# A change to a kernel

A Trainium2 kernel in raw Bass. Each change is traced through the code before it is run; then its result is given, and at the end why.

## The inputs

The reference program's inputs, by name, type and shape:

~~~text
x: float32 [16, 112, 256]
ctx_1024: float32 [16, 375, 256]
mask_Bx1xSxS2_ff1: float32 [16, 1, 112, 375]
g_xattn: float32 [2]
g_ffn: float32 [2]
L0_xattn_Wq: float32 [256, 1024]
L0_xattn_Wk: float32 [256, 1024]
L0_xattn_Wv: float32 [256, 1024]
L0_xattn_Wo: float32 [1024, 256]
L0_xattn_bo: float32 [256]
L0_ffn_w_gate: float32 [768, 256]
L0_ffn_w_up: float32 [768, 256]
L0_ffn_w_down: float32 [256, 768]
L1_xattn_wq_w: float32 [256, 256]
L1_xattn_wq_b: float32 [256]
L1_xattn_wk_w: float32 [256, 256]
L1_xattn_wk_b: float32 [256]
L1_xattn_wv_w: float32 [256, 256]
L1_xattn_wv_b: float32 [256]
L1_xattn_wo_w: float32 [256, 256]
L1_xattn_wo_b: float32 [256]
L1_ffn_norm_weight: float32 [256]
L1_ffn_router_w: float32 [8, 256]
L1_ffn_sw1: float32 [256, 1024]
L1_ffn_sb1: float32 [1024]
L1_ffn_sw2: float32 [1024, 256]
L1_ffn_sb2: float32 [256]
L1_ffn_ew1: float32 [8, 256, 1024]
L1_ffn_eb1: float32 [8, 1024]
L1_ffn_ew2: float32 [8, 1024, 256]
L1_ffn_eb2: float32 [8, 256]
~~~

## The kernel

This version passes the check below. Parts that the changes do not touch are left out, as marked.

~~~python
import concourse.bass as bass
from concourse import mybir
from contextlib import ExitStack
F32 = mybir.dt.float32
F16 = mybir.dt.float16
U32 = mybir.dt.uint32
I32 = mybir.dt.int32
ALU = mybir.AluOpType
ACT = mybir.ActivationFunctionType
AX = mybir.AxisListType
B, S, D, NC = 16, 112, 256, 375
T = B * S
KD = D // 128
NKV, KV = 3, 125
H = 16
DH0, DH1 = 64, 16
# ... lines 17 to 30 left out
NP = H // 2
# ... lines 32 to 35 left out
def wait(eng, sem, n):
    if not (isinstance(n, int) and n <= 0):
        eng.wait_ge(sem, n)
class Chain:
    def __init__(self, eng, sem):
        self.eng, self.sem, self.n = eng, sem, 0
# ... lines 42 to 45 left out
def make_allocators(nc, ctx):
    def sb(name, shape, dt=F32):
        return ctx.enter_context(nc.sbuf_tensor(name, shape, dt))
    def ps(name, shape, dt=F32):
        return ctx.enter_context(nc.psum_tensor(name, shape, dt))
    def sem(name):
        return ctx.enter_context(nc.semaphore(name))
# ... lines 53 to 61 left out
        sb, ps, sem = make_allocators(nc, ctx)
# ... lines 63 to 83 left out
def norm_phase(nc, tag, x_res, ident32, xh, xl, n_out=None, rms_w=None, quant=None):
    with ExitStack() as ctx:
        sb, ps, sem = make_allocators(nc, ctx)
# ... lines 87 to 96 left out
        chain, var_ready, std_ready = sem(f"{tag}_chain"), sem(f"{tag}_var_ready"), sem(f"{tag}_std_ready")
# ... lines 98 to 182 left out
        sb, ps, sem = make_allocators(nc, ctx)
# ... lines 184 to 207 left out
def products(nc, out, pairs):
    n = len(pairs)
    for i, (wh, wl, mh, ml) in enumerate(pairs):
        nc.tensor.matmul(out, wh, mh, start=(i == 0), stop=False)
        nc.tensor.matmul(out, wh, ml, start=False, stop=False)
        last = nc.tensor.matmul(out, wl, mh, start=False, stop=(i == n - 1))
    return last
def attention0_phase(nc, A, x_res, xh, xl, ident32, ident16, tanh_g):
    SC = float(DH0) ** -0.5 / (WS * WS)
    with ExitStack() as ctx:
        sb, ps, sem = make_allocators(nc, ctx)
        wq, wk, wv = (sb(f"a0_{n}", [128, 2, KD, IN0], F16) for n in ("wq", "wk", "wv"))
# ... lines 220 to 227 left out
        bo = sb("a0_bo", [S, D])
        bo_g = sb("a0_bo_g", [S, D])
        gate = sb("a0_gate", [S, 1])
        ctx32 = sb("a0_ctx32", [128, KD, NC])
        ch, cl = sb("a0_ch", [128, KD, NC], F16), sb("a0_cl", [128, KD, NC], F16)
        ks = sb("a0_ks", [128, H, NC], F16)
        qs = sb("a0_qs", [128, H, 2, S], F16)
        vh, vl = sb("a0_vh", [KV, NKV, IN0], F16), sb("a0_vl", [KV, NKV, IN0], F16)
# ... lines 236 to 239 left out
        rsum, rinv = sb("a0_rsum", [S, H]), sb("a0_rinv", [S, H])
        on = sb("a0_on", [S, IN0])
# ... lines 242 to 244 left out
        ps_o = ps("a0_ps_o", [128, 2, 512])
        ps_j = ps("a0_ps_j", [128, 2, 512])
# ... lines 247 to 253 left out
        FIRST = ["K0", "Q0", "K1", "K2", "K3", "K4", "K5"]
        JOBS = [["K6", "V00"], ["K7", "V01"], ["V02", "Q1"], ["V10", "V11", "OT0"], ["V12", "OT1"], ["K0", "Q0"],
                ["K1", "K2"], ["K3", "K4", "K5"]]
        BODY = [n for js in JOBS for n in js]
# ... lines 258 to 303 left out
        def number(b, name):
            if isinstance(b, int) and b < 1:
                if name in NEXTS:
                    return (FIRST.index(name) if b < 0 else
                            len(FIRST) - len(LASTS) + BODY.index(name))
                return len(FIRST) + [n for n in BODY if n not in LASTS].index(name)
            if isinstance(b, int) and b == B:
                return B * len(BODY) + (len(FIRST) - len(LASTS) - (len(BODY) - NEXT)) + LASTS.index(name)
            return b * len(BODY) + (len(FIRST) - len(LASTS) + BODY.index(name))
        def bank_of(b, name):
            if isinstance(b, int):
                return number(b, name) % 2
            return (len(FIRST) - len(LASTS) + BODY.index(name)) % 2
# ... lines 317 to 419 left out
            def evacuate(name, bank, number):
                wait(act, job_done, number + 1)
                if name[0] == "V":
                    c, t = int(name[1]), int(name[2])
                    last = nc.scalar.activation(vh[:, t, c * 512:(c + 1) * 512], ps_j[0:KV, bank, :], ACT.Copy)
                elif name[0] == "K":
                    p = int(name[1])
                    for i in range(2):
                        r = slice(64 * i, 64 * i + 64)
                        last = nc.scalar.activation(ks[r, 2 * p + i, :], ps_j[r, bank, 0:NC], ACT.Copy)
                elif name[0] == "Q":
                    p = int(name[1])
                    for i in range(2):
                        r = slice(64 * i, 64 * i + 64)
                        last = nc.scalar.activation(
                            qs[r, 8 * p + i:8 * p + 8:2, 0, :],
                            ps_j[r, bank, 0:4 * S].rearrange("p (h s) -> p h s", h=4), ACT.Copy)
                else:
                    k = 4 * int(name[2])
                    last = nc.scalar.activation(flat(oth[:, k:k + 4, :]), ps_j[:, bank, 0:4 * S], ACT.Copy)
                last.then_inc(job_hi, 1)
# ... lines 441 to 443 left out
            def body(b, steps):
                for what, arg, off in steps:
                    if what == "S":
                        act.wait_ge(max_ready, b * NP + (arg + 1))
                        wait(act, pl_done, b * NP + (arg - 1))
                        for i in range(2):
                            h = 2 * arg + i
                            nc.scalar.activation(p32[:, arg % 2, i, :], ps_s[0:S, i, 0:NC], ACT.Exp,
                                                 bias=nb[:, arg % 2, i:i + 1], scale=SC,
                                                 accum_out=rsum[:, h:h + 1]).then_inc(exp_done, 1)
                    elif what == "H":
                        act.wait_ge(exp_done, b * H + (2 * arg + 2))
                        wait(act, p_transposed, b * H + 2 * (arg - 3))
                        nc.scalar.activation(ph[:, arg % 4, :, :], p32[:, arg % 2, :, :], ACT.Copy
                                             ).then_inc(ph_done, 1)
                    elif what == "C":
                        act.wait_ge(job_done, number(b, "V12") + 1)
                        split_context(b + 1)
                    elif what == "J":
                        evacuate(arg, bank_of(b, arg), number(b, arg))
            batches(act, "act", body)
        @block.gpsimd
        def _(pool):
# ... lines 467 to 472 left out
            with pool.Fori(0, B) as b:
                xb = x_res[:, bass.ds(b, 1), :].rearrange("p a d -> p (a d)")
# ... lines 475 to 479 left out
        def _(dve):
# ... lines 481 to 487 left out
            def evacuate(name, bank, number, dup_wait):
                wait(dve, job_hi, number + 1)
                if name[0] == "V":
                    c, t = int(name[1]), int(name[2])
                    cc = slice(c * 512, (c + 1) * 512)
                    last = nc.vector.tensor_tensor(vl[:, t, cc], ps_j[0:KV, bank, :], vh[:, t, cc], ALU.subtract)
                elif name[0] == "K":
                    p = int(name[1])
                    for i in range(2):
                        r, o = slice(64 * i, 64 * i + 64), slice(64 - 64 * i, 128 - 64 * i)
                        last = nc.vector.tensor_tensor(ks[o, 2 * p + i, :], ps_j[r, bank, 0:NC],
                                                       ks[r, 2 * p + i, :], ALU.subtract)
                elif name[0] == "Q":
                    p = int(name[1])
                    for i in range(2):
                        r = slice(64 * i, 64 * i + 64)
                        hh = slice(8 * p + i, 8 * p + 8, 2)
                        last = nc.vector.tensor_tensor(
# ... lines 506 to 509 left out
                    for i in range(2):
                        r, o = slice(64 * i, 64 * i + 64), slice(64 - 64 * i, 128 - 64 * i)
                        hh = slice(8 * p + i, 8 * p + 8, 2)
                        last = nc.vector.tensor_copy(qs[o, hh, :, :], qs[r, hh, :, :])
                else:
                    k = 4 * int(name[2])
                    last = nc.vector.tensor_tensor(flat(otl[:, k:k + 4, :]), ps_j[:, bank, 0:4 * S],
# ... lines 517 to 523 left out
            n0 = link.n
            def body(b, steps):
                c = 0
                def chained(instruction):
                    nonlocal c
                    c += 1
                    instruction.then_inc(chain, 1)
                    dve.wait_ge(chain, b * (NP + 2) + (n0 + c - (0 if isinstance(b, int) and b == 0 else 1)))
                for what, arg, off in steps:
                    bb = b + off
# ... lines 534 to 552 left out
                    elif what == "O":
                        hh = slice(8 * arg, 8 * arg + 8)
# ... lines 555 to 563 left out
                    elif what == "W":
                        xb = x_res[:, bass.ds(bb, 1), :].rearrange("p a d -> p (a d)")
# ... lines 566 to 569 left out
def feed_forward0_phase(nc, A, x_res, xh, xl, sx, ident32, tanh_g):
    with ExitStack() as ctx:
        sb, ps, sem = make_allocators(nc, ctx)
# ... lines 573 to 588 left out
        NJ = 2 * OC0
# ... lines 590 to 592 left out
        def _(pe):
            def group(g):
                for j in range(NJ):
                    w, o = (wup, wgt)[j // OC0], j % OC0
                    wait(pe, copied, g * NJ + (j - 5))
                    mm = products(nc, pj[:, j % 6, 0:GW], [
# ... lines 599 to 604 left out
            for t in range(B):
# ... lines 606 to 610 left out
                mm = products(nc, po[0:S, t % 2, 0:D], [
# ... lines 612 to 661 left out
        def add_down(dve, g, gate):
            for t in range(g * TG, (g + 1) * TG):
                dve.wait_ge(down_done, t + 1)
                nc.vector.scalar_tensor_tensor(out=x_res[:, t, :], in0=po[0:S, t % 2, 0:D], scalar=gate[:],
                                               in1=x_res[:, t, :], op0=ALU.mult, op1=ALU.add).then_inc(x_done, 1)
        @block.vector
        def _(dve):
# ... lines 669 to 673 left out
            with dve.Fori(0, NG) as g:
                for i, src in enumerate((U, G)):
                    dve.wait_ge(copied, g * NJ + (i + 1) * OC0)
# ... lines 677 to 729 left out
def quantise_weights(nc, A, wup, wgt, wdn, ident32):
    NU, ND = OC0 * D, KD * FF0
    NW = 2 * NU + ND
    with ExitStack() as ctx:
        sb, ps, sem = make_allocators(nc, ctx)
# ... lines 735 to 738 left out
        w_in, chain, ready, transposed, hi_done, lo_done = (sem(f"qw_{n}") for n in (
# ... lines 740 to 757 left out
        def _(dve):
            link = Chain(dve, chain)
            blocks = lambda a: a[:].rearrange("p (n b) -> p n b", b=QBLK)
            spread = lambda a: a[:].unsqueeze(2).to_broadcast([128, NW // QBLK, QBLK])
# ... lines 762 to 764 left out
            link(nc.vector.reciprocal(binv[:], bscale[:]))
# ... lines 766 to 769 left out
            for n, (dst, k, c0, srcs) in enumerate(groups):
                dve.wait_ge(hi_done, n + 1)
                cc = slice(c0, c0 + 128 * len(srcs))
                nc.vector.scalar_tensor_tensor(out=dst[:, 1, k, cc], in0=tp[:, n % 4, 0:128 * len(srcs)], scalar=WS,
                                               in1=dst[:, 0, k, cc], op0=ALU.mult, op1=ALU.subtract
                                               ).then_inc(lo_done, 1)
        @block.tensor
        def _(pe):
            pe.wait_ge(ready, 1)
            for n, (dst, k, c0, srcs) in enumerate(groups):
                if n >= 4:
                    pe.wait_ge(lo_done, n - 3)
                for i, s in enumerate(srcs):
                    mm = nc.tensor.transpose(tp[:, n % 4, i * 128:(i + 1) * 128], q[:, s:s + 128], ident32[:])
                mm.then_inc(transposed, 1)
        @block.scalar
        def _(act):
            for n, (dst, k, c0, srcs) in enumerate(groups):
                act.wait_ge(transposed, n + 1)
                nc.scalar.activation(dst[:, 0, k, c0:c0 + 128 * len(srcs)], tp[:, n % 4, 0:128 * len(srcs)],
                                     ACT.Copy, scale=WS).then_inc(hi_done, 1)
def attention1_phase(nc, A, x_res, xh, xl, ident32, ident16, tanh_g):
# ... lines 792 to 797 stand in the diff
        split_phase(nc, "a1w", [
            (A[f"L1_xattn_{n}_w"].rearrange("(k p) n -> p k n", p=128), flat(w[:, 0]), flat(w[:, 1]))
            for n, w in (("wk", wk), ("wq", wq), ("wv", wv), ("wo", wo))], KD * D)
        maskt = sb("a1_mask", [S, B, NC])
        bias_in = sb("a1_bias_in", [128, 3, KD])
        bias = sb("a1_bias", [128, 3, KD])
        bo, bo_g = sb("a1_bo", [S, D]), sb("a1_bo_g", [S, D])
        gate = sb("a1_gate", [S, 1])
        own = sb("a1_own", [128, HG], F16)
        ctx32 = sb("a1_ctx32", [128, KD, NC])
        ch, cl = sb("a1_ch", [128, KD, NC], F16), sb("a1_cl", [128, KD, NC], F16)
        kh, kl = sb("a1_kh", [128, KD, NC], F16), sb("a1_kl", [128, KD, NC], F16)
        q2 = sb("a1_q2", [128, KD, 2, S], F16)
        qm = sb("a1_qm", [128, H, 2, S], F16)
        vh, vl = sb("a1_vh", [KV, NKV, D], F16), sb("a1_vl", [KV, NKV, D], F16)
# ... lines 813 to 816 left out
        pt = sb("a1_pt", [KV, 4, 2, NKV, 128], F16)
        mx, nb = sb("a1_mx", [S, 2, 2]), sb("a1_nb", [S, 2, 2])
        rsum, rinv = sb("a1_rsum", [S, B * H]), sb("a1_rinv", [S, H])
        on = sb("a1_on", [S, D])
        oth, otl = sb("a1_oth", [128, KD, S], F16), sb("a1_otl", [128, KD, S], F16)
        ps_s = ps("a1_ps_s", [128, 2, 512])
        ps_t = ps("a1_ps_t", [128, 2, 1024], F16)
        ps_o = ps("a1_ps_o", [128, 512])
        ps_w = ps("a1_ps_w", [128, 512])
# ... lines 826 to 886 stand in the diff
        block = ctx.enter_context(nc.Block())
        @block.sync
        def _(sp):
            sp.dma_start(ctx32[:], A["ctxT"][:, :, 0:NC].rearrange("k p n -> p k n")).then_inc(ctx_in, 16)
            sp.dma_start(bias_in[:], A["L1_qkv_bT"]).then_inc(small_in, 16)
            sp.dma_start(bo[:], A["L1_xattn_wo_b"].partition_broadcast(S)).then_inc(small_in, 16)
            sp.dma_start(maskt[:], A["mask"].rearrange("b s n -> s b n")).then_inc(mask_in, 16)
            with sp.Fori(1, B) as b:
                sp.wait_ge(ctx_lo, b)
                sp.dma_start(ctx32[:], A["ctxT"][:, :, bass.ds(b * NC, NC)].rearrange("k p n -> p k n")
                             ).then_inc(ctx_in, 16)
        @block.tensor
        def _(pe):
# ... lines 900 to 908 stand in the diff
                         ch[:, k, :], cl[:, k, :]) for k in range(KD)])
                elif name[0] == "Q":
                    last = products(nc, ps_j[:, bank, 0:S], [
                        (wq[:, 0, k, i * 128:(i + 1) * 128], wq[:, 1, k, i * 128:(i + 1) * 128],
                         xh[:, k, bass.ds(b_next * S, S)], xl[:, k, bass.ds(b_next * S, S)]) for k in range(KD)])
                else:
                    for k in range(KD):
# ... lines 916 to 936 stand in the diff
                            for n, (part, keys) in enumerate(((0, kh), (0, kl), (1, kh))):
# ... lines 938 to 945 stand in the diff
                                for t in range(NKV):
                                    c = (part * NKV + t) * S
                                    mm = nc.tensor.transpose(ps_t[0:KV, i, c:c + S],
# ... lines 949 to 979 stand in the diff
            walk(pe, "pe", body)
        @block.scalar
        def _(act):
            wait(act, small_in, 32)
            nc.scalar.mul(bias[:], bias_in[:], WS).then_inc(bias_ready, 1)
            wait(act, bias_ready, 1)
            def split_context(b):
                wait(act, ctx_in, 16 * b + 16)
                nc.scalar.activation(ch[:], ctx32[:], ACT.Copy).then_inc(ctx_hi, 1)
            def evacuate(name, bank, number, copies=None):
# ... lines 990 to 996 stand in the diff
                elif name[0] == "Q":
                    if copies is not None:
                        wait(act, qm_ready, copies)
                    nc.scalar.activation(q2[:, i, 0, :], ps_j[:, bank, 0:S], ACT.Identity, bias=bias[:, 0, i:i + 1]
                                         ).then_inc(job_hi, 1)
                else:
                    for k in range(KD):
                        last = nc.scalar.activation(oth[:, k, :], ps_j[:, bank, k * S:(k + 1) * S], ACT.Identity,
                                                    bias=bias[:, 2, k:k + 1])
# ... lines 1006 to 1042 stand in the diff
            nc.gpsimd.memset(pt[:], 0.0).then_inc(pt_zeroed, 1)
            nc.gpsimd.memset(own[:], 1.0).then_inc(own_made, 1)
            wait(pool, own_made, 1)
            nc.gpsimd.affine_select(out=own[:], in_=own[:], compare_op=ALU.is_ge, fill=0.0, base=0,
                                    pattern=[[-DH1, HG]], channel_multiplier=1).then_inc(own_made, 1)
            wait(pool, own_made, 2)
            nc.gpsimd.affine_select(out=own[:], in_=own[:], compare_op=ALU.is_ge, fill=0.0, base=DH1 - 1,
                                    pattern=[[DH1, HG]], channel_multiplier=-1).then_inc(own_made, 1)
            wait(pool, own_made, 3)
            def own_rows(g, number):
                wait(pool, job_lo, number + 1)
                nc.gpsimd.tensor_tensor(
# ... lines 1055 to 1080 stand in the diff
                nc.vector.tensor_tensor(cl[:], ctx32[:], ch[:], ALU.subtract).then_inc(ctx_lo, 1)
            def low(out, src, b, hi):
                return nc.vector.scalar_tensor_tensor(out=out, in0=src, scalar=b, in1=hi, op0=ALU.add,
                                                      op1=ALU.subtract)
            def evacuate(name, bank, number):
# ... lines 1086 to 1092 stand in the diff
                    last = low(q2[:, i, 1, :], ps_j[:, bank, 0:S], bias[:, 0, i:i + 1], q2[:, i, 0, :])
                else:
                    for k in range(KD):
                        last = low(otl[:, k, :], ps_j[:, bank, k * S:(k + 1) * S], bias[:, 2, k:k + 1], oth[:, k, :])
# ... lines 1097 to 1141 stand in the diff
                                scalar=-3.0e38, op0=ALU.add, op1=ALU.max, accum_out=mx[:, arg % 2, i:i + 1])
# ... lines 1143 to 1166 stand in the diff
def router_phase(nc, A, xh, xl, own_gate, slot_idx, tile_expert, tile_b1, wT, b2, xg, ident32, tanh_g):
    with ExitStack() as ctx:
        sb, ps, sem = make_allocators(nc, ctx)
        rw = sb("r_w", [128, 2, KD, E], F16)
        split_phase(nc, "rw", [(A["router_wT"], flat(rw[:, 0]), flat(rw[:, 1]))], KD * E)
# ... lines 1172 to 1183 left out
        before = sb("r_before", [S, 128], F16)
        ones = sb("r_ones", [S, 128], F16)
        sums = sb("r_sums", [128, 2, B, E])
        count = sb("r_count", [128, B, E])
# ... lines 1188 to 1198 left out
        names = ("b1_in", "b2_in", "logits", "exp_done", "chain", "consts", "both_ready", "ranked", "wts_ready",
                 "ones_set", "transposed", "wT_hi", "b2_hi", "split_done", "z_set", "cleared")
        (b1_in, b2_in, logits, exp_done, chain, consts, both_ready, ranked, wts_ready, ones_set, transposed,
         wT_hi, b2_hi, split_done, z_set, cleared) = (sem(f"r_{n}") for n in names)
        block = ctx.enter_context(nc.Block())
        @block.sync
        def _(sp):
# ... lines 1206 to 1208 left out
            sp.dma_start(xg.rearrange("(p r) d -> p r d", p=128),
                         zeros[:].unsqueeze(1).to_broadcast([128, MAXT, D])).then_inc(cleared, 16)
# ... lines 1211 to 1226 left out
        def _(pe):
            for t in range(B):
                tt = slice(t * S, (t + 1) * S)
                mm = products(nc, pr[0:S, t * E:(t + 1) * E], [
                    (xh[:, k, tt], xl[:, k, tt], rw[:, 0, k, :], rw[:, 1, k, :]) for k in range(KD)])
            mm.then_inc(logits, 1)
            pe.wait_ge(consts, 1)
            pe.wait_ge(both_ready, 1)
            for i, m in enumerate((before, ones)):
                mm = nc.tensor.matmul(pc[:, i, 0:B * E], m[:], both[:].rearrange("p t e -> p (t e)"),
                                      start=True, stop=True)
            mm.then_inc(ranked, 1)
            pe.wait_ge(wts_ready, 1)
            for t in range(B):
                mm = nc.tensor.transpose(pT[0:E, t // 4, (t % 4) * S:(t % 4 + 1) * S], wts[:, t, :],
                                         ident32[0:S, 0:S])
            mm.then_inc(transposed, 1)
        @block.scalar
        def _(act):
            act.wait_ge(logits, 1)
            nc.scalar.activation(ex[:], pr[0:S, 0:B * E].rearrange("p (t e) -> p t e", t=B), ACT.Exp,
                                 scale=-1.0 / WS).then_inc(exp_done, 1)
            act.wait_ge(b2_in, 16)
            nc.scalar.activation(b2[:, 0], b2_32[:], ACT.Copy, scale=WS).then_inc(b2_hi, 1)
            act.wait_ge(consts, 1)
            act.wait_ge(transposed, 1)
            nc.scalar.activation(wT[0:E, 0].rearrange("p (g t) s -> p g (t s)", g=4), pT[0:E, :, 0:4 * S],
                                 ACT.Copy).then_inc(wT_hi, 1)
        @block.vector
        def _(dve):
            link = Chain(dve, chain)
            dve.wait_ge(exp_done, 1)
# ... lines 1259 to 1316 left out
            for j in range(HC1):
                last = nc.vector.tensor_tensor(bsel[:, :, j, :], reach[:],
# ... lines 1319 to 1329 left out
def shared_expert_phase(nc, A, x_res, xh, xl, norm, wh, wl, wT, b2, slot_idx, xg, tanh_g):
    LAG, RING = 3, 4
# ... lines 1332 to 1334 left out
    with ExitStack() as ctx:
        sb, ps, sem = make_allocators(nc, ctx)
# ... lines 1337 to 1340 left out
        hh, hl = sb("s_hh", [128, RING, GW], F16), sb("s_hl", [128, RING, GW], F16)
# ... lines 1342 to 1443 left out
        def _(pe):
# ... lines 1445 to 1447 left out
            def second(g, j):
# ... lines 1449 to 1455 left out
                for i in range(TG):
                    ii, r = slice(i * S, (i + 1) * S), j % RING
                    for part, (a, b) in enumerate(((hh, w2h), (hh, w2l), (hl, w2h))):
                        mm = nc.tensor.matmul(p2[0:S, i, 0:D], a[:, r, ii], b[:, j, :], start=False,
# ... lines 1460 to 1477 left out
def routed_experts_phase(nc, x_res, wh, wl, own_gate, slot_idx, tile_expert, tile_b1, xg, yg, out, ident32):
    RT = 4
    with ExitStack() as ctx:
        sb, ps, sem = make_allocators(nc, ctx)
# ... lines 1482 to 1484 left out
        hh, hl = sb("e_hh", [128, 2, FF1], F16), sb("e_hl", [128, 2, FF1], F16)
# ... lines 1486 to 1514 left out
            def body(i, par):
                if given(i, 0, MAXT - 2):
                    load(i + 1, 1 - par)
# ... lines 1518 to 1566 left out
            def body(i, par):
                if given(i, 0, MAXT - 2):
                    split_x(i + 1, 1 - par)
                if given(i, 0, MAXT - 1):
                    for c in range(2):
                        n = i * 2 + c
                        act.wait_ge(biased, n + 1)
                        wait(act, h_lo, n - 1)
                        nc.scalar.activation(h32[:, c, :], hb[:, c, :], ACT.Relu, scale=1.0 / WS
                                             ).then_inc(relu_done, 1)
                        act.wait_ge(relu_done, n + 1)
                        wait(act, down_done, i - 1)
                        nc.scalar.activation(hh[:, par, c * 512:(c + 1) * 512], h32[:, c, :], ACT.Copy
                                             ).then_inc(h_hi, 1)
# ... lines 1581 to 1625 left out
            def body(i, par):
                if given(i, 1, MAXT):
                    pool.wait_ge(y_ready, i)
                    nc.gpsimd.dma_start(yg[bass.ds((i - 1) * 128, 128), :], y[:, 1 - par, :]
                                        ).then_inc(y_outs[1 - par], 16)
# ... lines 1631 to 1639 left out
def moe_phase(nc, A, x_res, xh, xl, ident32, tanh_g, xg, yg, out):
    with ExitStack() as ctx:
        sb, ps, sem = make_allocators(nc, ctx)
# ... lines 1643 to 1648 left out
        with ExitStack() as c2:
            norm = c2.enter_context(nc.sbuf_tensor("norm", [S, B, D], F32))
            with ExitStack() as c3:
                rms_w = c3.enter_context(nc.sbuf_tensor("rms_w", [S, D], F32))
                w_in = c3.enter_context(nc.semaphore("rms_in"))
# ... lines 1654 to 1664 left out
        sb, ps, sem = make_allocators(nc, ctx)
        x_res = sb("x_res", [S, B, D])
        ident32, ident16 = sb("ident32", [128, 128]), sb("ident16", [128, 128], F16)
        gates, tanh_g = sb("gates", [128, 4]), sb("tanh_g", [128, 4])
# ... lines 1669 to 1727 left out
~~~

## The check

Each version is built for the chip and then run in the instruction-level simulator with its race detector on. The run must end, and the outputs must be finite and agree with the reference within bounds. A version can fail by a data race, a semaphore race, a deadlock, NaN or inf, wrong values, a read of memory that it has not written, or a refusal by the build. The simulator fills memory that was never written with NaN and refuses most reads of bytes that still belong to an earlier tile.

## Change 1, to the kernel above

~~~diff
--- before.py
+++ after.py
@@ -792,6 +792,7 @@
     SC = float(DH1) ** -0.5 / (WS * WS)
     FILL = -1.0e9 / SC
     HG = 8
+    HD = HG * DH1
     with ExitStack() as ctx:
         sb, ps, sem = make_allocators(nc, ctx)
         wq, wk, wv, wo = (sb(f"a1_{n}", [128, 2, KD, D], F16) for n in ("wq", "wk", "wv", "wo"))
@@ -826,61 +827,53 @@
         ps_j = ps("a1_ps_j", [128, 2, 512])
         names = ("small_in", "mask_in", "ctx_in", "pt_zeroed", "own_made", "ctx_hi", "ctx_lo", "scored", "masked",
                  "max_ready", "exp_done", "ph_done", "pl_done", "p_transposed", "pt0_ready", "pt1_ready", "pv_done",
-                 "job_done", "job_hi", "job_lo", "qm_ready", "o_ready", "wo_done", "x_done", "chain", "bias_ready")
+                 "job_done", "job_hi", "job_lo", "qm_ready", "o_ready", "wo_done", "x_done", "chain", "bias_ready", "bo_scaled", "bo_added")
         (small_in, mask_in, ctx_in, pt_zeroed, own_made, ctx_hi, ctx_lo, scored, masked, max_ready, exp_done,
          ph_done, pl_done, p_transposed, pt0_ready, pt1_ready, pv_done, job_done, job_hi, job_lo, qm_ready,
-         o_ready, wo_done, x_done, chain, bias_ready) = (sem(f"a1_{n}") for n in names)
-        def steps(engine, first, last):
+         o_ready, wo_done, x_done, chain, bias_ready, bo_scaled, bo_added) = (sem(f"a1_{n}") for n in names)
+        FIRST = ["K0", "Q0"]
+        JOBS = [["K1"], ["Q1"], ["V0"], ["V1"], ["Q0"], ["OT"], ["K0"], []]
+        BODY = [n for js in JOBS for n in js]
+        def order(engine, b):
+            first, last, drain = b == 0, b == B - 1, b == B
             out = []
             for p in range(NP):
-                lag2 = [("T", p - 2) if p >= 2 else ("T'", NP + p - 2)] if p >= 2 or not first else []
-                lag3 = [("P", p - 3) if p >= 3 else ("P'", NP + p - 3)] if p >= 3 or not first else []
-                if engine == "act":
-                    out += lag2
-                out.append(("S", p))
+                j = [("J", n, 0) for n in JOBS[p]
+                     if not (first and n == "OT") and not (last and n in FIRST) and (not drain or n == "OT")]
+                lag2 = ([("T", p - 2, 0)] if p >= 2 and not drain else [("T", NP + p - 2, -1)] if p < 2 and not first
+                        else [])
+                lag3 = ([("P", p - 3, 0)] if p >= 3 and not drain else [("P", NP + p - 3, -1)] if p < 3 and not first
+                        else [])
+                scores = [] if drain else [("S", p, 0)]
+                context = [("C", None, 0)] if not last and not drain else []
                 if engine == "pe":
-                    out += lag2
-                if p == 3 and not first:
-                    out.append(("J", "OT"))
-                if p == 4 and not last:
-                    out += [("J", "K0"), ("J", "Q0")]
-                out += lag3
-                if p == 2:
-                    if not first:
-                        out.append(("O'", None))
-                    out += [("J", "V0"), ("J", "V1"), ("J", "V2")]
-                    if not last:
-                        out.append(("C", None))
-                if p == 3 and not first:
-                    out.append(("W'", None))
-                if p == 7 and not last:
-                    out += [("J", "K1"), ("J", "Q1")]
-                if engine == "act":
-                    out.append(("H", p))
-                if engine == "dve":
-                    out[out.index(("S", p))] = ("S", p, lag2)
+                    out += scores + lag2 + j + lag3 + ([("W", None, -1)] if p == 6 and not first else [])
+                elif engine == "act":
+                    out += lag2 + j + scores + [("H", p, 0)] * len(scores) + (context if p == 3 else [])
+                elif engine == "pool":
+                    out += scores + j
+                else:
+                    out += [("O", 1, -1)] * (p == 3 and not first) + [("O", 0, 0)] * (p == 7 and not drain)
+                    out += [("W", None, -1)] * (p == 7 and not first)
+                    out += [("S", p, 0, lag2)] if scores else lag2
+                    out += j + (context if p == 4 else [])
             return out
-        TAIL = [("P'", 5), ("T'", 6), ("P'", 6), ("T'", 7), ("P'", 7), ("O'", None), ("J", "OT"), ("W'", None)]
-        FIRST = ["K0", "Q0", "K1", "Q1"]
-        jobs = [a for w, a in steps("pe", False, False) if w == "J"]
-        NJ = len(jobs)
-        jobs0 = [a for w, a in steps("pe", True, False) if w == "J"]
-        N0 = len(FIRST) + len(jobs0)
-        jobs_last = [a for w, a in steps("pe", False, True) if w == "J"]
-        def job_number(b, kind, name):
-            if kind == "first":
-                return len(FIRST) + jobs0.index(name)
-            if kind == "tail":
-                return N0 + (B - 2) * NJ + len(jobs_last)
-            return b * NJ + (N0 - NJ + (jobs_last if kind == "last" else jobs).index(name))
-        def bank_of(kind, name):
-            return job_number(0 if kind == "mid" else B - 1, kind, name) % 2
+        def number(b, name):
+            if isinstance(b, int) and b < 0:
+                return FIRST.index(name)
+            if isinstance(b, int) and b == 0:
+                return len(FIRST) + [n for n in BODY if n != "OT"].index(name)
+            if isinstance(b, int) and b == B:
+                return B * len(BODY) - 1
+            return b * len(BODY) + (len(FIRST) - 1 + BODY.index(name))
+        def bank_of(name):
+            return BODY.index(name) % 2
         def walk(eng, engine, body):
-            body(0, "first", steps(engine, True, False))
+            body(0, order(engine, 0))
             with eng.Fori(1, B - 1) as b:
-                body(b, "mid", steps(engine, False, False))
-            body(B - 1, "last", steps(engine, False, True))
-            body(B, "tail", TAIL)
+                body(b, order(engine, 1))
+            body(B - 1, order(engine, B - 1))
+            body(B, order(engine, B))
         def copy_probabilities(copy, h, i):
             return copy(pt[:, h % 4, :, :, 0:S].rearrange("p a t s -> p (a t) s"),
                         ps_t[0:KV, i, 0:2 * NKV * S].rearrange("p (a s) -> p a s", a=2 * NKV))
@@ -900,9 +893,11 @@
             def project(name, bank, b_next):
                 i = int(name[1]) if name != "OT" else 0
                 if name[0] == "V":
-                    last = products(nc, ps_j[0:KV, bank, 0:D], [
-                        (ch[:, k, i * KV:(i + 1) * KV], cl[:, k, i * KV:(i + 1) * KV], wv[:, 0, k, :], wv[:, 1, k, :])
-                        for k in range(KD)])
+                    hc = slice(i * HD, (i + 1) * HD)
+                    for t in range(NKV):
+                        kt = slice(t * KV, (t + 1) * KV)
+                        last = products(nc, ps_j[0:KV, bank, t * HD:(t + 1) * HD], [
+                            (ch[:, k, kt], cl[:, k, kt], wv[:, 0, k, hc], wv[:, 1, k, hc]) for k in range(KD)])
                 elif name[0] == "K":
                     last = products(nc, ps_j[:, bank, 0:NC], [
                         (wk[:, 0, k, i * 128:(i + 1) * 128], wk[:, 1, k, i * 128:(i + 1) * 128],
@@ -916,21 +911,17 @@
                         last = nc.tensor.transpose(ps_j[:, bank, k * S:(k + 1) * S], on[:, k * 128:(k + 1) * 128],
                                                    ident32[0:S, 0:S])
                 last.then_inc(job_done, 1)
-            wait(pe, ctx_lo, 1)
+            pe.wait_ge(ctx_lo, 1)
             for n, name in enumerate(FIRST):
-                if n >= 2:
-                    wait(pe, job_lo, n - 1)
-                project(name, n % 2, 0)
-            def body(b, kind, order):
-                for what, arg in order:
-                    bb = b - 1 if "'" in what else b
+                wait(pe, job_lo, n)
+                project(name, bank_of(name), 0)
+            def body(b, steps):
+                for what, arg, off in steps:
+                    bb = b + off
                     if what == "S":
                         if arg % 4 == 0:
-                            wait(pe, qm_ready, b * 2 + (1 + arg // 4))
-                            if kind == "first":
-                                wait(pe, job_lo, 1 + 2 * (arg // 4))
-                            elif arg == 0:
-                                wait(pe, job_lo, b * NJ + (N0 - NJ))
+                            pe.wait_ge(qm_ready, b * 2 + (1 + arg // 4))
+                            pe.wait_ge(job_lo, (number(b - 1, "K0") if arg == 0 else number(b, "K1")) + 1)
                         for i in range(2):
                             h = 2 * arg + i
                             wait(pe, masked, b * NP + arg)
@@ -938,8 +929,8 @@
                                 last = nc.tensor.matmul(ps_s[0:S, i, 0:NC], qm[:, h, part, :], keys[:, h // HG, :],
                                                         start=(n == 0), stop=(n == 2))
                             last.then_inc(scored, 1)
-                    elif what[0] == "T":
-                        wait(pe, pl_done, bb * NP + (arg + 1))
+                    elif what == "T":
+                        pe.wait_ge(pl_done, bb * NP + (arg + 1))
                         for i in range(2):
                             wait(pe, (pt0_ready, pt1_ready)[i], bb * NP + arg)
                             for part, src in enumerate((ph, pl)):
@@ -949,31 +940,31 @@
                                                              src[:, arg % 4, i, t * KV:(t + 1) * KV],
                                                              ident16[0:S, 0:S])
                             mm.then_inc(p_transposed, 1)
-                    elif what[0] == "P":
+                    elif what == "P":
                         if arg == 0:
-                            wait(pe, job_lo, job_number(b, kind, "V2") + 1)
-                            if kind != "first":
-                                wait(pe, o_ready, b)
+                            pe.wait_ge(job_lo, number(b, "V0") + 1)
+                            wait(pe, o_ready, b * 2 - 1)
+                        if arg == 4:
+                            pe.wait_ge(job_lo, number(b, "V1") + 1)
+                            wait(pe, x_done, b)
                         for i in range(2):
                             h = 2 * arg + i
-                            wait(pe, (pt0_ready, pt1_ready)[i], bb * NP + (arg + 1))
+                            pe.wait_ge((pt0_ready, pt1_ready)[i], bb * NP + (arg + 1))
                             hc = slice(h * DH1, (h + 1) * DH1)
-                            mm = products(nc, ps_o[:, hc], [
+                            c = h % HG * DH1
+                            mm = products(nc, (ps_o, ps_w)[h // HG][:, c:c + DH1], [
                                 (pt[:, h % 4, 0, t, :], pt[:, h % 4, 1, t, :], vh[:, t, hc], vl[:, t, hc])
                                 for t in range(NKV)])
                             mm.then_inc(pv_done, 1)
                     elif what == "J":
-                        n = job_number(b, kind, arg)
-                        wait(pe, job_lo, n - 1)
+                        wait(pe, job_lo, number(b, arg) - (0 if isinstance(b, int) or arg == BODY[0] else 1))
                         if arg == "K0":
-                            wait(pe, ctx_lo, b + 2)
+                            pe.wait_ge(ctx_lo, b + 2)
                         if arg == "OT":
-                            wait(pe, o_ready, b)
-                        project(arg, bank_of(kind, arg), b + 1)
-                    elif what[0] == "W":
-                        wait(pe, job_lo, job_number(b, kind, "OT") + 1)
-                        if kind != "first":
-                            wait(pe, x_done, b - 1)
+                            pe.wait_ge(o_ready, b * 2)
+                        project(arg, bank_of(arg), b + (1 if arg == "Q0" else 0))
+                    elif what == "W":
+                        pe.wait_ge(job_lo, number(b, "OT") + 1)
                         mm = products(nc, ps_w[0:S, 0:D], [
                             (oth[:, k, :], otl[:, k, :], wo[:, 0, k, :], wo[:, 1, k, :]) for k in range(KD)])
                         mm.then_inc(wo_done, 1)
@@ -990,7 +981,9 @@
                 wait(act, job_done, number + 1)
                 i = int(name[1]) if name != "OT" else 0
                 if name[0] == "V":
-                    nc.scalar.activation(vh[:, i, :], ps_j[0:KV, bank, 0:D], ACT.Copy).then_inc(job_hi, 1)
+                    nc.scalar.activation(vh[:, :, i * HD:(i + 1) * HD],
+                                         ps_j[0:KV, bank, 0:NKV * HD].rearrange("p (t n) -> p t n", t=NKV), ACT.Copy
+                                         ).then_inc(job_hi, 1)
                 elif name[0] == "K":
                     nc.scalar.activation(kh[:, i, :], ps_j[:, bank, 0:NC], ACT.Identity, bias=bias[:, 1, i:i + 1]
                                          ).then_inc(job_hi, 1)
@@ -1006,37 +999,34 @@
                     last.then_inc(job_hi, 1)
             split_context(0)
             for n, name in enumerate(FIRST):
-                evacuate(name, n % 2, n)
-            def body(b, kind, order):
-                for what, arg in order:
-                    bb = b - 1 if "'" in what else b
+                evacuate(name, bank_of(name), n)
+            def body(b, steps):
+                for what, arg, off in steps:
+                    bb = b + off
                     if what == "S":
-                        wait(act, max_ready, b * NP + (arg + 1))
-                        if not (kind == "first" and arg < 2):
-                            wait(act, pl_done, b * NP + (arg - 1))
+                        act.wait_ge(max_ready, b * NP + (arg + 1))
+                        wait(act, pl_done, b * NP + (arg - 1))
                         for i in range(2):
                             h = 2 * arg + i
                             nc.scalar.activation(p32[:, arg % 2, i, :], s2[:, arg % 2, i, :], ACT.Exp,
                                                  bias=nb[:, arg % 2, i:i + 1], scale=SC,
                                                  accum_out=rsum[:, bass.ds(b * H + h, 1)]).then_inc(exp_done, 1)
                     elif what == "H":
-                        wait(act, exp_done, b * H + (2 * arg + 2))
-                        if not (kind == "first" and arg < 4):
-                            wait(act, p_transposed, b * H + 2 * (arg - 3))
+                        act.wait_ge(exp_done, b * H + (2 * arg + 2))
+                        wait(act, p_transposed, b * H + 2 * (arg - 3))
                         nc.scalar.activation(ph[:, arg % 4, :, :], p32[:, arg % 2, :, :], ACT.Copy
                                              ).then_inc(ph_done, 1)
-                    elif what[0] == "T":
+                    elif what == "T":
                         h = 2 * arg + 1
-                        wait(act, p_transposed, bb * H + (h + 1))
-                        if not (kind == "first" and h < 4):
-                            wait(act, pv_done, bb * H + (h - 3))
+                        act.wait_ge(p_transposed, bb * H + (h + 1))
+                        wait(act, pv_done, bb * H + (h - 3))
                         copy_probabilities(nc.scalar.copy, h, 1).then_inc(pt1_ready, 1)
                     elif what == "C":
-                        wait(act, job_done, job_number(b, kind, "V2") + 1)
+                        act.wait_ge(job_done, number(b, "V1") + 1)
                         split_context(b + 1)
                     elif what == "J":
-                        evacuate(arg, bank_of(kind, arg), job_number(b, kind, arg),
-                                 b * 2 + (1 + (arg == "Q1")) if arg[0] == "Q" else None)
+                        evacuate(arg, bank_of(arg), number(b, arg),
+                                 b * 2 + (1 if arg == "Q0" else 0) if arg[0] == "Q" else None)
             walk(act, "act", body)
         @block.gpsimd
         def _(pool):
@@ -1055,26 +1045,27 @@
                     qm[:, g * HG:(g + 1) * HG, :, :].rearrange("p h a s -> p h (a s)"),
                     q2[:, g, :, :].rearrange("p a s -> p (a s)").unsqueeze(1).to_broadcast([128, HG, 2 * S]),
                     own[:].unsqueeze(2).to_broadcast([128, HG, 2 * S]), ALU.mult).then_inc(qm_ready, 1)
-            own_rows(0, 1)
-            own_rows(1, 3)
-            def body(b, kind, order):
-                for what, arg in order:
+            own_rows(0, FIRST.index("Q0"))
+            pool.wait_ge(bo_scaled, 1)
+            with pool.Fori(0, B) as b:
+                xb = x_res[:, bass.ds(b, 1), :].rearrange("p a d -> p (a d)")
+                nc.gpsimd.tensor_tensor(xb, xb, bo_g[:], ALU.add).then_inc(bo_added, 1)
+            def body(b, steps):
+                for what, arg, off in steps:
                     if what == "S":
-                        wait(pool, ph_done, b * NP + (arg + 1))
-                        if not (kind == "first" and arg < 4):
-                            wait(pool, p_transposed, b * H + 2 * (arg - 3))
+                        pool.wait_ge(ph_done, b * NP + (arg + 1))
+                        wait(pool, p_transposed, b * H + 2 * (arg - 3))
                         nc.gpsimd.tensor_tensor(pl[:, arg % 4, :, :], p32[:, arg % 2, :, :], ph[:, arg % 4, :, :],
                                                 ALU.subtract).then_inc(pl_done, 1)
                     elif arg in ("Q0", "Q1"):
-                        g = int(arg[1])
-                        wait(pool, scored, b * H + HG * (g + 1))
-                        own_rows(g, job_number(b, kind, arg))
+                        wait(pool, scored, b * H + (HG if arg == "Q0" else 0))
+                        own_rows(int(arg[1]), number(b, arg))
             walk(pool, "pool", body)
         @block.vector
         def _(dve):
             link = Chain(dve, chain)
             wait(dve, bias_ready, 1)
-            nc.vector.tensor_scalar(bo_g[:], bo[:], tanh_g[0:S, 1:2], None, ALU.mult)
+            nc.vector.tensor_scalar(bo_g[:], bo[:], tanh_g[0:S, 1:2], None, ALU.mult).then_inc(bo_scaled, 1)
             link(nc.vector.tensor_scalar(gate[:], tanh_g[0:S, 1:2], 1.0 / (WS * WS), None, ALU.mult))
             def split_context(b):
                 wait(dve, ctx_hi, b + 1)
@@ -1086,7 +1077,10 @@
                 wait(dve, job_hi, number + 1)
                 i = int(name[1]) if name != "OT" else 0
                 if name[0] == "V":
-                    last = nc.vector.tensor_tensor(vl[:, i, :], ps_j[0:KV, bank, 0:D], vh[:, i, :], ALU.subtract)
+                    hc = slice(i * HD, (i + 1) * HD)
+                    last = nc.vector.tensor_tensor(
+                        vl[:, :, hc], ps_j[0:KV, bank, 0:NKV * HD].rearrange("p (t n) -> p t n", t=NKV),
+                        vh[:, :, hc], ALU.subtract)
                 elif name[0] == "K":
                     last = low(kl[:, i, :], ps_j[:, bank, 0:NC], bias[:, 1, i:i + 1], kh[:, i, :])
                 elif name[0] == "Q":
@@ -1097,45 +1091,36 @@
                 last.then_inc(job_lo, 1)
             split_context(0)
             for n, name in enumerate(FIRST):
-                evacuate(name, n % 2, n)
+                evacuate(name, bank_of(name), n)
             wait(dve, pt_zeroed, 1)
+            dve.wait_ge(bo_added, B)
             wait(dve, mask_in, 16)
             n0 = link.n
-            def count(order):
-                return sum({"S": 2, "O'": 1, "W'": 1}.get(step[0], 0) for step in order)
-            per = count(steps("dve", False, False))
-            c_first = count(steps("dve", True, False))
-            def body(b, kind, order):
+            per = 2 * NP + 2
+            def body(b, steps):
                 c = 0
                 def chained(instruction):
                     nonlocal c
                     c += 1
                     instruction.then_inc(chain, 1)
-                    if kind == "first":
-                        wait(dve, chain, n0 + c)
-                    elif kind == "tail":
-                        wait(dve, chain, n0 + c_first + (B - 2) * per + per + c)
-                    else:
-                        wait(dve, chain, b * per + (n0 + c_first - per + c))
-                def first_probabilities(what, arg):
-                    bb = b - 1 if "'" in what else b
+                    dve.wait_ge(chain, b * per + (n0 + c - (0 if isinstance(b, int) and b == 0 else 1)))
+                def first_probabilities(arg, off):
                     h = 2 * arg
-                    wait(dve, p_transposed, bb * H + (h + 1))
-                    if not (kind == "first" and h < 4):
-                        wait(dve, pv_done, bb * H + (h - 3))
+                    dve.wait_ge(p_transposed, (b + off) * H + (h + 1))
+                    wait(dve, pv_done, (b + off) * H + (h - 3))
                     copy_probabilities(nc.vector.tensor_copy, h, 0).then_inc(pt0_ready, 1)
-                for what, arg, *between in order:
+                for what, arg, off, *between in steps:
+                    bb = b + off
                     if what == "S":
-                        wait(dve, scored, b * H + (2 * arg + 2))
+                        dve.wait_ge(scored, b * H + (2 * arg + 2))
                         mb = maskt[:, bass.ds(b, 1), :].to_broadcast([S, 2, NC])
                         ins = nc.vector.tensor_tensor(s1[:], ps_s[0:S, :, 0:NC], mb, ALU.mult)
                         ins.then_inc(masked, 1)
-                        wait(dve, masked, b * NP + (arg + 1))
+                        dve.wait_ge(masked, b * NP + (arg + 1))
                         chained(nc.vector.tensor_scalar(fill[:], s1[:], 0.0, FILL, ALU.is_equal, ALU.mult))
-                        if not (kind == "first" and arg < 2):
-                            wait(dve, exp_done, b * H + 2 * (arg - 1))
-                        for step in between[0]:
-                            first_probabilities(*step)
+                        wait(dve, exp_done, b * H + 2 * (arg - 1))
+                        for _, pair, distance in between[0]:
+                            first_probabilities(pair, distance)
                         for i in range(2):
                             ins = nc.vector.tensor_tensor_reduce(
                                 out=s2[:, arg % 2, i, :], in0=s1[:, i, :], in1=fill[:, i, :], scale=1.0,
@@ -1143,24 +1128,24 @@
                         chained(ins)
                         nc.vector.tensor_scalar(nb[:, arg % 2, :], mx[:, arg % 2, :], -SC, None, ALU.mult
                                                 ).then_inc(max_ready, 1)
-                    elif what[0] == "T":
-                        first_probabilities(what, arg)
+                    elif what == "T":
+                        first_probabilities(arg, off)
                     elif what == "C":
                         split_context(b + 1)
-                    elif what == "O'":
-                        wait(dve, exp_done, b * H)
-                        chained(nc.vector.reciprocal(rinv[:], rsum[:, bass.ds((b - 1) * H, H)]))
-                        wait(dve, pv_done, b * H)
+                    elif what == "O":
+                        hh = slice(arg * HG, (arg + 1) * HG)
+                        dve.wait_ge(exp_done, bb * H + HG * (arg + 1))
+                        chained(nc.vector.reciprocal(rinv[:, hh], rsum[:, bass.ds(bb * H + arg * HG, HG)]))
+                        dve.wait_ge(pv_done, bb * H + HG * (arg + 1))
                         nc.vector.tensor_tensor(
-                            on[:].rearrange("p (h d) -> p h d", h=H),
-                            ps_o[0:S, 0:D].rearrange("p (h d) -> p h d", h=H),
-                            rinv[:].unsqueeze(2).to_broadcast([S, H, DH1]), ALU.mult).then_inc(o_ready, 1)
+                            on[:, arg * HD:(arg + 1) * HD].rearrange("p (h d) -> p h d", h=HG),
+                            (ps_o, ps_w)[arg][0:S, 0:HD].rearrange("p (h d) -> p h d", h=HG),
+                            rinv[:, hh].unsqueeze(2).to_broadcast([S, HG, DH1]), ALU.mult).then_inc(o_ready, 1)
                     elif what == "J":
-                        evacuate(arg, bank_of(kind, arg), job_number(b, kind, arg))
-                    elif what == "W'":
-                        xb = x_res[:, bass.ds(b - 1, 1), :].rearrange("p a d -> p (a d)")
-                        chained(nc.vector.tensor_tensor(xb, xb, bo_g[:], ALU.add))
-                        wait(dve, wo_done, b)
+                        evacuate(arg, bank_of(arg), number(b, arg))
+                    elif what == "W":
+                        xb = x_res[:, bass.ds(bb, 1), :].rearrange("p a d -> p (a d)")
+                        dve.wait_ge(wo_done, b)
                         nc.vector.scalar_tensor_tensor(out=xb, in0=ps_w[0:S, 0:D], scalar=gate[:], in1=xb,
                                                        op0=ALU.mult, op1=ALU.add).then_inc(x_done, 1)
             walk(dve, "dve", body)
~~~

### Trace

1. Hunks in order.
 - `HD = HG * DH1` is 128.
 - Semaphores `bo_scaled` and `bo_added` are new. `steps`, `TAIL` and `job_number` give way to `FIRST`, `JOBS`, `order`, `number`, `bank_of`, `walk`.
 - PE: a V job now makes one half of the columns for all three key tiles (`ps_j` bank, 384 columns). The waits in S, T, P, J and W are rewritten. P splits between `ps_o` and `ps_w`.
 - ACT: the V evacuation is 3-D into `vh`; the waits are renumbered; C sits at p=3.
 - Pool: it adds `bo_g` into `x_res` over all b. `own_rows` is renumbered.
 - DVE: it waits on `bo_added`; O is split into halves; W loses its bias add; the chain count is `2 * NP + 2`.

2. Semaphores first. `bo_scaled` is raised by the DVE write of `bo_g`, and Pool has `pool.wait_ge(bo_scaled, 1)` before reading it. Pool raises `bo_added` 16 times and DVE has `dve.wait_ge(bo_added, B)` before any W. Does Pool wait on something behind DVE's wait? `own_rows(0, 1)` needs `job_lo` 2, which the DVE loop over `FIRST` raises before that wait. No cycle there. Pool operands are SBUF only.

3. V job: `ps_j[0:KV, bank, t * HD:(t + 1) * HD]` reaches column 384, inside one bank of 512 fp32. The three groups run one after another. The Trainium skill's PSUM page says a first matmul clears bits, not data, over the bank, and each group here is finished before the next opens, so the earlier columns keep their data.

4. P: heads 0-7 go to `ps_o`, 8-15 to `ps_w`. Does W overwrite unread sums in `ps_w`? Pairs 4-6 and 7 of batch b-1 end at PE p=2 of b; O(1) reads at DVE p=3; OT waits `o_ready, b * 2`, which is O(1) of b-1 (the order of increments is O0(0)=1, O1(0)=2, O0(1)=3). W at p=6 waits for OT's `job_lo`. Then P(4) at p=7 waits `x_done` b, which DVE's W raises after reading. The reuse is closed. `ps_o`: P(0) waits `o_ready` 2b-1, which is O0(b-1). Closed too.

5. `qm` and `q2`: `qm_ready` runs Q0 initial=1, Q1(0)=2, Q0(0)=3. Scores wait 2b+1 and 2b+2, which match. ACT's `copies` are 2b+1 for Q0 and 2b for Q1, the last readers of each `q2` half. Pool's rewrite of `qm` waits `scored` at b*16+8 for Q0 and b*16 for Q1, after the heads concerned. Good.

6. Chain: a full batch has 16 from S and two from O, 18 = `per`. At b=0, O(1) is absent, giving 17, and later batches use `- 1`: at b=1 the first value is 18+n0+1-1 = n0+18. Consistent.

7. Job numbering, first trips. `BODY` = K1, Q1, V0, V1, Q0, OT, K0, seven names. `FIRST` gives jobs 0 and 1. At b=0 OT is filtered: K1=2, Q1=3, V0=4, V1=5, Q0=6, K0=7. At b=1, `b * len(BODY) + (len(FIRST) - 1 + BODY.index(name))`: K1=8, Q1=9, V0=10, V1=11, Q0=12, OT=13, K0=14. At b=2 K1=15. These match the issue order. `bank_of` gives K1 and the previous K0 both bank 0, and `arg == BODY[0]` makes K1 wait for the full count, so that pair is covered.

8. Middle trip, b=7: K1=50, K0=56, next K1=57. The other jobs wait `number - 1`, which frees the bank used two jobs back. Fine.

9. Last trip, b=15. `order(engine, 15)` has `last` true, so `not (last and n in FIRST)` drops Q0 and K0. The jobs issued are K1, Q1, V0, V1, OT. Is the numbering adjusted for the dropped Q0, which stands before OT in `BODY`? `number` has cases for b<0, b==0 and b==B only. For b=15 the general line gives K1=106, Q1=107, V0=108, V1=109, OT=105+1+5=111.

10. Counting `job_lo` by hand: 2 from `FIRST`, 6 from b=0, 7*14=98 from b=1..14, so 106; then K1, Q1, V0, V1 bring it to 110. OT at b=15 is truly job 110.

11. PE at that step: `wait(pe, job_lo, number(b, arg) - (0 if isinstance(b, int) or arg == BODY[0] else 1))`. b is the integer 15, so it waits for 111-0 = 111. Only 110 evacuations can have happened, and `evacuate` on DVE is the only printed source of `job_lo`. The next increment is the evacuation of this same OT, which waits for ACT's `job_hi`, and that stands behind a `job_done` that PE has not issued.

12. Is there another route to 111? ACT's evacuation of OT waits `job_done` 112, but `job_done` is 110 at that point, so ACT stops in p=5 as well. DVE's waits `job_hi` 112. Even past PE's wait, ACT's 112 would need the drain's OT. The drain formula `B * len(BODY) - 1` is 111, the same number as OT at 15. Total jobs are 2+6+98+5+1=112, so 111 is right for the drain and one too high for OT at b=15.

13. Other early exposures: `kh[:, 0, :]` is rewritten by K0 at p=6, whose `job_done` follows PE's scores of pairs 0-3; the Trainium skill's TensorE page says matmuls complete in program order, so those reads are over. `vh` halves: V1 at p=3 follows P(7) of the prior batch at p=2; V0's half was last read at p=6 of that batch. `ctx32` and `ch`: ACT's C waits for V1, whose completion follows K1, and K0 waits `ctx_lo` b+2. No earlier fault is seen.

14. Forecast: batches 0 to 14 run cleanly on the printed lines, then in batch 15 PE waits for `job_lo` 111 with 110 as its ceiling. This holds on every schedule, so a hang is expected.

Verdict before the run: it deadlocks (chance of passing: 3 in 100).

### Result

The version deadlocked.

~~~text
DeadlockException: Deadlock detected!
simulate(): machine quiescent with 11 timeline(s) still parked — deadlock:
  Core 0: DVE waits for ACT, ACT waits for PE, PE waits for DVE.
  The program has branches, so an instruction said to be still to come may never run.
  Core 0: DVE is stuck at I-7195 (TensorScalarPtr, kernel.py:1074): a1_job_hi (Sem205) is 110 and must be >= 112. ACT I-6497 (Activation, kernel.py:997) would add 1, but comes 1 instruction after I-6496, where ACT is stuck; 1 more instruction would add to it.
  Core 0: ACT is stuck at I-6496 (Activation, kernel.py:997): a1_job_done (Sem204) is 110 and must be >= 112. PE I-5854 (Matmult, kernel.py:911) would add 1, but comes 2 instructions after I-5852, where PE is stuck; 1 more instruction would add to it.
  Core 0: PE is stuck at I-5852 (EventSemaphore, just before kernel.py:911): a1_job_lo (Sem206) is 110 and must be >= 111. DVE I-7196 (TensorScalarPtr, kernel.py:1074) would add 1, but comes 1 instruction after I-7195, w
~~~

## Trying a fix

Steps 9 to 12 found it: PE's `a1_job_lo` 110 against 111, and the 112 awaited by ACT on `a1_job_done` and DVE on `a1_job_hi`, come from `number(15, "OT")` counting the dropped `Q0`. `number` needs a last-batch case; every engine uses it. The message is cut.

~~~diff
--- before.py
+++ after.py
@@ -866,4 +866,6 @@
             if isinstance(b, int) and b == B:
                 return B * len(BODY) - 1
+            if isinstance(b, int) and b == B - 1:
+                return b * len(BODY) + (len(FIRST) - 1 + [n for n in BODY if n not in FIRST].index(name))
             return b * len(BODY) + (len(FIRST) - 1 + BODY.index(name))
         def bank_of(name):
~~~

In batch 15 `OT` becomes 105 + 1 + 4 = 110, so PE waits for 110 and ACT and DVE for 111; `W` then waits for 111. `K1` to `V1` keep 106 to 109 and the drain keeps 111. `V1` and `OT` share bank 1, but the full wait covers that. In the drain `o_ready` reaches 32 and the chain n0 + 288. The remaining risk is a fault in the tail or a later phase that the hang hid. Chance of passing: 90 in 100.

The patched version passed the check.

The run confirms the recount: batch 15, the drain and the later phases end within bounds; the patched version was not run on a chip. The patch cures the fault. It corrects the count, adds no order and gives up no part of the change. In the cause, "every engine uses it" is too wide: the printed `sp` block makes no call to `number`, and Pool calls it only for `Q0` and `Q1`.

## Why change 1 failed

A closed job number is right only while every job that it counts ahead is issued. In batch 15 `order` drops Q0, which stands before OT in `BODY`, and the last line of `number` counts it still. The old `job_number` took its index from `jobs_last`, a list drawn from the same `steps` that issued the jobs. A chip would hang too, because these are ordinary semaphore waits, and the increments that they need stand only behind these same waits.

The trace in hindsight. The forecast was right. Steps 9 to 11 decided it, and step 12 foresaw the waits of ACT and DVE that the message prints. The recounts in steps 7, 8 and 10 hold. The failing run reached 110, so nothing before OT of batch 15 had stopped it.

To carry over. When a job list is filtered differently in the first, last and drain trips, and a closed formula numbers the jobs, count the jobs actually issued in each special trip and compare the number of every job that stands after a dropped one.
